# A change to a kernel

A Trainium2 kernel in raw Bass. Each change is traced through the code before it is run; then its result is given, and at the end why.

## The inputs

From the reference program:

~~~python
kernel_name = 'mk_sandwich_d2_jaxref_r8_a6b464'
~~~

The reference program's inputs, by name, type and shape:

~~~text
L0_attn_x: float32 [8, 256, 256]
L0_attn_Wq: float32 [256, 256]
L0_attn_Wk: float32 [256, 256]
L0_attn_Wv: float32 [256, 256]
L0_attn_Wo: float32 [256, 256]
L0_ffn_Wr: float32 [64, 256]
L0_ffn_router_bias: float32 [64]
L0_ffn_affinity: float32 [64, 4]
L0_ffn_te_W1: float32 [128, 256]
L0_ffn_te_b1: float32 [128]
L0_ffn_te_W2: float32 [4, 128]
L0_ffn_te_b2: float32 [4]
L0_ffn_Wg: float32 [64, 256, 64]
L0_ffn_Wu: float32 [64, 256, 64]
L0_ffn_Wd: float32 [64, 64, 256]
L0_ffn_Sg: float32 [2, 256, 256]
L0_ffn_Su: float32 [2, 256, 256]
L0_ffn_Sd: float32 [2, 256, 256]
L1_attn_Wq: float32 [128, 256]
L1_attn_Wk: float32 [128, 256]
L1_attn_Wv: float32 [256, 256]
L1_attn_Wog: float32 [256, 256]
L1_attn_Wig: float32 [8, 256]
L1_attn_big: float32 [8]
L1_attn_Wfg: float32 [8, 256]
L1_attn_bfg: float32 [8]
L1_attn_gamma: float32 [8, 32]
L1_attn_Wout: float32 [256, 256]
L1_ffn_w_gate: float32 [256, 1024]
L1_ffn_w_up: float32 [256, 1024]
L1_ffn_w_down: float32 [1024, 256]
~~~

## The kernel

This version passes the check below. Parts that the changes do not touch are left out, as marked.

~~~python
from contextlib import ExitStack
import numpy as np
import concourse.bass as bass
from concourse import mybir
ALU = mybir.AluOpType
ACT = mybir.ActivationFunctionType
AXX = mybir.AxisListType.X
F32 = mybir.dt.float32
F32R = mybir.dt.float32r
BF16 = mybir.dt.bfloat16
U32 = mybir.dt.uint32
P = 128
NB, T, D = 8, 256, 256
NT = NB * T // P
KC = D // P
NPASS = 2
NU = 2
NUNIT = NPASS * NU
H0, HD0 = 16, 16
H1, QK1, DV1 = 8, 16, 32
E, FE, TOPK, ND = 64, 64, 4, 4
NPAIR = E // 2
NSH = 4
NJ = NPAIR + NSH
RING = 4
BW = 2 * KC * P + D
NI = 8
STEPS = NUNIT * NI
CAP = 15.0
NEG = -3.0e38
LN_EPS, HEAD_EPS = 1e-5, 1e-6
class Chain:
    def __init__(self, eng, sem, base=0):
        self.eng, self.sem, self.base, self.n = eng, sem, base, 0
    def __call__(self, ins):
        self.n += 1
        ins.then_inc(self.sem, 1)
        self.eng.wait_ge(self.sem, self.base + self.n)
def build(nc, io, out):
    ctx = ExitStack()
    with ctx:
        def sb(name, shape, dt=F32):
            return ctx.enter_context(nc.sbuf_tensor(name, shape, dt))
        def sem(name):
            return ctx.enter_context(nc.semaphore(name))
        S = [ctx.enter_context(nc.psum_tensor(f"S{i}", [P, 512], F32)) for i in range(4)]
        T0 = ctx.enter_context(nc.psum_tensor("T0", [P, 512], F32))
        T1 = ctx.enter_context(nc.psum_tensor("T1", [P, 512], F32))
        Z = ctx.enter_context(nc.psum_tensor("Z", [P, 512], F32))
        O = ctx.enter_context(nc.psum_tensor("O", [P, 512], F32))
        TB = [T0, T1]
# ... lines 52 to 54 left out
        identb = sb("identb", [P, P], BF16)
        mask_ts = sb("mask_ts", [P, P], BF16)
# ... lines 57 to 69 left out
            def view(shape, dt=F32):
                n = int(np.prod(shape[1:]))
                words = n if dt in (F32, U32) else (n + 1) // 2
                v = arena[0:shape[0], at[0]:at[0] + words]
                at[0] += words
                assert at[0] * 4 <= nbytes, (name, at[0] * 4)
                if dt != F32:
                    v = v.bitcast(dt)
                if len(shape) == 3:
                    v = v.rearrange("p (a b) -> p a b", b=shape[2])
                if len(shape) == 4:
                    v = v.rearrange("p (a b c) -> p a b c", b=shape[2], c=shape[3])
                return v
            def rewind():
                at[0] = 0
            return view, rewind
        view, rewind = views("attn_w", 24 * 1024)
# ... lines 87 to 102 left out
        bfg15 = view([H1, 1])
        raw = sb("raw", [P, RING, BW])
        parts = sb("parts", [P, NI * 2 * BW + 4096], F32R)
        wpart = parts[:, 0:4 * BW].rearrange("p (a k w) -> p a k w", a=2, k=2)
        selE = parts[:, 4 * BW:4 * BW + E * FE].rearrange("p (e f) -> p e f", e=E)
        hp = parts[:, NI * 2 * BW:NI * 2 * BW + 2048].rearrange("p (m k t) -> p m k t", m=2, k=2)
        cpart = parts[:, NI * 2 * BW + 2048:]
        words = [0]
        def in_parts(n):
            words[0] += 2 * KC * n
            return parts[:, words[0] - 2 * KC * n:words[0]].rearrange("p (k c w) -> p k c w", k=2, c=KC)
        wq_p, wk_p, wv_p, wo_p, xn_p, z_p = (in_parts(n) for n in (512, 512, D, D, T, T))
        lastw = parts[:, 0:NI * 2 * BW].rearrange("p (n k w) -> p n k w", n=NI, k=2)
        hsp = parts[:, NI * 2 * BW:].rearrange("p (k j t) -> p k j t", k=2, j=4)
        te1 = sb("te1", [P, KC, P])
        te_b1 = sb("te_b1", [P, 1])
        te2 = sb("te2", [P, ND])
        te_b2 = sb("te_b2", [NB, ND])
        aff = sb("aff", [ND, E])
        rbias = sb("rbias", [P, E])
        lg_all = sb("lg_all", [P, NT, E])
        xmT = sb("xmT", [P, KC, NB])
        view, rewind = views("work", 42 * 1024)
        xn = view([P, 2, D])
        xnT = view([P, KC, T])
        tmp = view([P, 2, D])
        qT = view([P, 4, T])
        kT = view([P, 4, T])
        vpad = view([P, 2, H0, 2 * HD0])
        prob = [view([P, 2, 384]) for _ in range(3)]
        probT = [view([P, 2, 384]) for _ in range(2)]
        negmax = view([P, 2, H0])
        rowsum = view([P, 2, H0])
        xn2 = view([P, 2, D])
        xn2T = view([P, KC, T])
        rewind()
        tdx = view([ND, NB, P])
        eye2 = view([P, E])
        lg = view([P, NT, E])
        rsel = view([P, NT, E])
# ... lines 143 to 153 left out
        hf = [view([P, 512]) for _ in range(2)]
        tmp2 = view([P, 2, D])
        hb = view([P, 4, 512])
        ab = view([P, 4, 512])
        c1 = view([P, 1, 512], BF16)
        c2 = view([P, 2, 512], BF16)
        c3 = view([P, 3, 512], BF16)
        tallies = [view([P, 512], BF16) for _ in range(2)]
        rewind()
        view([P, 2, D])
        view([P, KC, T])
        view([P, 2, D])
        q1 = view([P, 2, T])
        k1 = view([P, 2, T])
        v1 = view([P, 2, H1, DV1 + 1])
        eo = view([P, 2, D])
        gi = view([H1, T])
        gf = view([H1, T])
        gls = view([H1, T])
        gF = view([H1, T])
        gm = view([H1, T])
        gAf = view([H1, T])
        gG = view([H1, T])
        ones1 = view([H1, T])
        gcol = view([P, 2, H1])
        em = view([P, 2, H1])
# ... lines 180 to 205 left out
        def hold(eng, name):
            eng.sem_inc(s[name], 1)
        def halves(bank):
            return bank[:].rearrange("p (a b) -> p a b", b=T)
        def bc(ap, shape):
            return ap.to_broadcast(shape)
# ... lines 212 to 224 left out
            def blocks(source, n, load):
                for j in range(n):
                    if not (isinstance(load, int) and load + j < RING):
                        sp.wait_ge(s["f_wl"], load + j - RING + 1)
                    sp.dma_start(raw[:, j % RING, :], source[j]).then_inc(s[f"w_raw{j % RING}"], 16)
# ... lines 230 to 241 left out
        def _(pool):
# ... lines 243 to 262 left out
            def ln_event(event, cp):
                pool.wait_ge(s["ln_mv"], event + 1)
                hold(pool, "turn_p")
                cp(pool.tensor_scalar(veps[:], mv[:, :, 1], LN_EPS, None, ALU.add))
                pool.tensor_tensor(rstd[:], veps[:], mhalf[:, 0:2], ALU.pow).then_inc(s["ln_rs"], 1)
# ... lines 268 to 282 left out
            def head_event(b, cp):
                pool.wait_ge(s["c_hv"], b + 1)
                hold(pool, "turn_p")
                cp(pool.tensor_scalar(hv, hv, 1.0 / DV1, HEAD_EPS, ALU.mult, ALU.add))
                pool.tensor_tensor(hv, hv, mhalf[:], ALU.pow).then_inc(s["c_hr"], 1)
# ... lines 288 to 304 left out
            for i in range(STEPS + 4):
                u, n = divmod(i, NI)
                if i >= 4:
                    k = i - 4
                    pool.wait_ge(s["d_hh"], k + 1)
                    pool.tensor_tensor(hsp[:, 1, k % 4, :], hb[:, k % 4, :], hsp[:, 0, k % 4, :],
                                       ALU.subtract).then_inc(s["d_hl"], 1)
                if i < STEPS and u and n in (5, 6):
                    ln_event(base + 2 * (u - 1) + n - 5, cp)
            for k in range(2):
                ln_event(base + 2 * (NUNIT - 1) + k, cp)
        @block.scalar
        def _(act):
            def input_copy(b):
                act.wait_ge(s["a_xt"], b + 1)
                act.activation(xn_p[:, 0], halves(O), ACT.Copy).then_inc(s["a_xtc"], 1)
            def query_copies(b, groups):
                for g in groups:
                    act.wait_ge(s["a_qk"], b * 4 + g + 1)
                    act.activation(qT[:, g, :], S[g][:, 0:T], ACT.Copy, scale=0.25).then_inc(s["a_q"], 1)
            def exponentials(b, u):
                act.wait_ge(s["a_mx"], b * 8 + u + 1)
                if u >= 3:
                    act.wait_ge(s["a_pt"], b * 8 + u - 2)
                for r in range(2):
                    h = 2 * u + r
                    bank = S[2 * (u % 2) + r]
                    act.activation(prob[u % 3][:, r, 0:128], bank[:, 0:128], ACT.Exp, bias=negmax[:, 0, h:h + 1],
                                   accum_out=rowsum[:, 0, h:h + 1])
                    last = act.activation(prob[u % 3][:, r, 128:384], bank[:, 128:384], ACT.Exp,
                                          bias=negmax[:, 1, h:h + 1], accum_out=rowsum[:, 1, h:h + 1])
                last.then_inc(s["a_exp"], 1)
            def next_input_copies(b):
                act.wait_ge(s["a_x2t"], b + 1)
                act.activation(xn2T, halves(O), ACT.Copy).then_inc(s["a_x2c"], 1)
                act.activation(xr[:, 0, :, bass.ds(b * T, T)], halves(O), ACT.Copy).then_inc(s["a_xall"], 1)
            def attention(b, first, last):
                for u in range(8):
                    exponentials(b, u)
                    if u == 4 and not first:
                        next_input_copies(b - 1)
                    if u == 6 and not last:
                        input_copy(b + 1)
                if not last:
                    query_copies(b + 1, range(4))
                act.wait_ge(s["a_pv"], b * 8 + 8)
                act.activation(z_p[:, 0], halves(Z), ACT.Copy).then_inc(s["a_ztc"], 1)
            act.wait_ge(s["w_a"], 80)
            for w, wp in ((wq0, wq_p), (wk0, wk_p), (wv0, wv_p), (wo0, wo_p)):
                act.activation(wp[:, 0], w, ACT.Copy).then_inc(s["a_wh"], 1)
            input_copy(0)
            query_copies(0, range(4))
# ... lines 357 to 362 left out
            act.wait_ge(s["w_te"], 96)
            act.activation(h1T[:], S[0][:, 0:NB], ACT.Gelu, bias=te_b1[:, 0:1], scale=1.0 / T).then_inc(s["t_h1c"], 1)
            act.wait_ge(s["t_sub"], 1)
            act.activation(td[:], tl[:], ACT.Exp).then_inc(s["t_exp"], 1)
            act.wait_ge(s["r_sub"], 1)
            act.activation(comb, lg, ACT.Exp).then_inc(s["r_exp"], 1)
            def high_weights(load, j):
                act.wait_ge(s[f"w_raw{j % RING}"], 16 * ((load + j) // RING + 1))
                if load + j >= 2:
                    act.wait_ge(s["f_blk"], load + j - 1)
                act.activation(wpart[:, j % 2, 0, :], raw[:, j % RING, :], ACT.Copy).then_inc(s["f_wh"], 1)
            def experts(p):
                for n in range(NU * NJ):
                    j, m = n // NU, n % NU
                    act.wait_ge(s["f_g"], p * NU * NJ + n + 1)
                    if p * NU * NJ + n >= 2:
                        act.wait_ge(s["f_h"], p * NU * NJ + n - 1)
                    act.activation(sgl[m], S[m][:], ACT.Silu).then_inc(s["f_sg"], 1)
                    act.wait_ge(s["f_h"], p * NU * NJ + n + 1)
                    act.activation(hp[:, m, 0, :], hf[m], ACT.Copy).then_inc(s["f_hh"], 1)
                    if m == 0 and p * NJ + j + 1 < NPASS * NJ:
                        high_weights(0, p * NJ + j + 1)
            high_weights(0, 0)
            for p in range(NPASS):
                experts(p)
                act.wait_ge(s["f_blk"], (p + 1) * NJ)
                for k, bank in enumerate((T0, T1, Z, O)):
                    if p:
                        act.wait_ge(s["f_added"], (p - 1) * 4 + k + 1)
                    act.activation(rows_sb[k], bank[:], ACT.Copy).then_inc(s["f_rows"], 1)
            def input_copy1(b):
                act.wait_ge(s["c_xt"], b + 1)
                act.activation(xnT, halves(T0), ACT.Copy).then_inc(s["c_xtc"], 1)
            def gate_functions(b):
                act.wait_ge(s["c_gt"], b + 1)
                act.activation(gi, T1[0:H1, 0:T], ACT.Tanh, bias=big15, scale=1.0 / CAP)
                act.activation(gf, T1[32:32 + H1, 0:T], ACT.Tanh, bias=bfg15, scale=1.0 / CAP).then_inc(s["c_tanh"], 1)
                act.wait_ge(s["c_tanh"], b + 1)
                act.activation(gf, gf, ACT.Exp, scale=-CAP).then_inc(s["c_ef"], 1)
                act.wait_ge(s["c_ef"], b + 1)
                act.activation(gls, gf, ACT.Ln, bias=1.0).then_inc(s["c_ls"], 1)
            def query_copies1(b):
                for g in range(2):
                    act.wait_ge(s["c_qk"], b * 2 + g + 1)
                    act.activation(q1[:, g, :], S[g][:, 0:T], ACT.Copy, scale=0.25).then_inc(s["c_q"], 1)
            def output_gate(b):
                act.wait_ge(s["c_vog"], b + 1)
                act.activation(eo, halves(S[3]), ACT.Exp, scale=-1.0).then_inc(s["c_eo"], 1)
                act.wait_ge(s["c_gcol"], b + 1)
                act.activation(em, T1[:, 16:32].rearrange("p (a b) -> p a b", b=H1), ACT.Exp,
                               scale=-1.0).then_inc(s["c_em"], 1)
            def final_input_copy(b):
                act.wait_ge(s["c_x4t"], b + 1)
                act.activation(xr[:, 0, :, bass.ds(b * T, T)], halves(T0), ACT.Copy).then_inc(s["c_xhi"], 1)
            def last_high_weights(n):
                act.wait_ge(s["w_ffn"], 16 * (n // RING + 1))
                act.activation(lastw[:, n, 0, :], raw[:, n % RING, :], ACT.Copy).then_inc(s["f_wh"], 1)
            def mlstm(b, first, last):
                for h in range(H1):
# ... lines 422 to 436 left out
                act.wait_ge(s["c_hoT"], b + 1)
                act.activation(hT, halves(T0), ACT.Copy).then_inc(s["c_hoTc"], 1)
                if not last:
                    output_gate(b + 1)
# ... lines 441 to 449 left out
            def silu(i):
                act.wait_ge(s["d_g"], i + 1)
                if i >= 2:
                    act.wait_ge(s["d_h"], i - 1)
                act.activation(sgl[i % 2], S[i % 2][:], ACT.Silu).then_inc(s["d_sg"], 1)
            def magnitudes(i):
                act.wait_ge(s["d_h"], i + 1)
                if i % 4 == 0 and i:
                    act.wait_ge(s["d_cmp"], i // 4)
                act.activation(ab[:, i % 4, :], hb[:, i % 4, :], ACT.Abs).then_inc(s["d_abs"], 1)
            def high_hidden(i):
                act.wait_ge(s["d_hs"], i + 1)
                if i >= 4:
                    act.wait_ge(s["d_dn"], i - 3)
                act.activation(hsp[:, 0, i % 4, :], hb[:, i % 4, :], ACT.Copy).then_inc(s["d_hh"], 1)
            silu(0)
            for i in range(STEPS + 3):
# ... lines 467 to 475 left out
        def _(pe):
            def transposes(src, bank):
                for t in range(2):
                    for c in range(KC):
                        last = pe.transpose(bank[:, c * T + t * P:c * T + (t + 1) * P], src[:, t, c * P:(c + 1) * P],
                                            ident[:])
                return last
            def project(dst, lhs, rhs, t):
                for c in range(KC):
                    last = pe.matmul(dst, lhs[:, c, t * P:(t + 1) * P], rhs[:, c, :], start=(c == 0), stop=(c == KC - 1))
                return last
# ... lines 487 to 490 left out
            def input_transposes(b):
                pe.wait_ge(s["a_xn"], b + 1)
                transposes(xn, O).then_inc(s["a_xt"], 1)
            def three(dst, a, b, start, stop):
                pe.matmul(dst, a(0), b(0), start=start, stop=False, skip_group_check=True)
                pe.matmul(dst, a(0), b(1), start=False, stop=False, skip_group_check=True)
                return pe.matmul(dst, a(1), b(0), start=False, stop=stop, skip_group_check=True)
            def project_parts(dst, lhs, rhs, t):
                for c in range(KC):
                    last = three(dst, lambda k: lhs[:, k, c, t * P:(t + 1) * P], lambda k: rhs[:, k, c, :],
                                 c == 0, c == KC - 1)
                return last
            def project_qk(b, g):
                if g == 0:
                    pe.wait_ge(s["a_xtl"], b + 1)
                for w, o in ((wq_p, 0), (wk_p, T)):
                    for c in range(KC):
                        last = three(S[g][:, o:o + T], lambda k: w[:, k, c, g * P:(g + 1) * P],
                                     lambda k: xn_p[:, k, c, :], c == 0, c == KC - 1)
                last.then_inc(s["a_qk"], 1)
            def project_v(b):
                for t in range(2):
                    last = project_parts(O[:, t * D:(t + 1) * D], xn_p, wv_p, t)
                last.then_inc(s["a_vps"], 1)
            def scores(b, u):
                if u >= 2:
                    pe.wait_ge(s["a_exp"], b * 8 + u - 1)
                for r in range(2):
                    h = 2 * u + r
                    g, p0 = h // 4, 32 * (h % 4)
                    bank = S[2 * (u % 2) + r]
                    q, k = qT[p0:p0 + HD0, g, :], kT[p0:p0 + HD0, g, :]
                    pe.matmul(bank[:, 0:128], q[:, 0:128], k[:, 0:128], start=True, stop=False)
                    pe.matmul(bank[:, 0:128], identb[:], mask_ts[:], start=False, stop=True)
                    pe.matmul(bank[:, 128:384], q[:, 128:256], k, start=True, stop=True)
                    last = pe.matmul(bank[:, 256:384], identb[:], mask_ts[:], start=False, stop=True,
                                     skip_group_check=True)
                last.then_inc(s["a_sc"], 1)
            def prob_transposes(b, u, first):
                pe.wait_ge(s["a_norm"], b * 8 + u + 1)
                if u >= 1:
                    pe.wait_ge(s["a_ptc"], b * 8 + u)
                elif not first:
                    pe.wait_ge(s["a_yr"], b)
                for r in range(2):
                    for c in range(3):
                        last = pe.transpose(TB[r][:, c * P:(c + 1) * P], prob[u % 3][:, r, c * P:(c + 1) * P],
                                            ident[:])
                last.then_inc(s["a_pt"], 1)
            def values(b, u):
                pe.wait_ge(s["a_ptc"], b * 8 + u + 1)
                p0, o = 32 * (u % 4), (u // 4) * T
                for r in range(2):
                    h, pt = 2 * u + r, probT[u % 2][:, r, :]
                    pe.matmul(Z[p0:p0 + 32, o:o + T], vpad[:, 0, h, :], pt[:, 0:256], start=(r == 0), stop=True,
                              skip_group_check=True)
                    last = pe.matmul(Z[p0:p0 + 32, o + 128:o + T], vpad[:, 1, h, :], pt[:, 256:384], start=False,
                                     stop=True, skip_group_check=True)
                last.then_inc(s["a_pv"], 1)
            def next_input_transposes(b):
                pe.wait_ge(s["a_xn2"], b + 1)
                transposes(xn2, O).then_inc(s["a_x2t"], 1)
            def router_logits(b):
                pe.wait_ge(s["a_xall"], b + 2)
                for t in range(2):
                    last = project(O[:, t * E:(t + 1) * E], xn2T, wr, t)
                last.then_inc(s["a_lg"], 1)
            def attention(b, first, last):
                pe.wait_ge(s["a_q"], b * 4 + 4)
                pe.wait_ge(s["a_k"], b * 4 + 4)
                for u in range(11):
                    if u < 8:
                        scores(b, u)
                    if u == 0:
                        pe.wait_ge(s["a_v"], b + 1)
                    if 2 <= u <= 9:
                        prob_transposes(b, u - 2, first)
                    if u == 4 and not first:
                        next_input_transposes(b - 1)
                    if u == 6 and not first:
                        router_logits(b - 1)
                    if u == 7 and not last:
                        if not first:
                            pe.wait_ge(s["a_lgc"], b)
                        input_transposes(b + 1)
                    if u >= 3:
                        values(b, u - 3)
                    if u == 8 and not last:
                        pe.wait_ge(s["a_exp"], b * 8 + 7)
                        project_qk(b + 1, 0)
                        project_qk(b + 1, 1)
                    if u == 9 and not last:
                        pe.wait_ge(s["a_exp"], b * 8 + 8)
                        project_qk(b + 1, 2)
                        project_qk(b + 1, 3)
                if not last:
                    project_v(b + 1)
                pe.wait_ge(s["a_ztl"], b + 1)
                for t in range(2):
                    last_mm = project_parts(T1[:, t * D:(t + 1) * D], z_p, wo_p, t)
                last_mm.then_inc(s["a_y"], 1)
# ... lines 592 to 622 left out
            ROWS = (T0, T1, Z, O)
            def gate_up(bank, which, w, tok):
                for c in range(KC):
                    o = (which * KC + c) * P
                    last = three(bank[:], lambda k: w[:, k, o:o + P], lambda k: xr[:, k, c, tok],
                                 c == 0, c == KC - 1)
                return last
            def rows_down(m, h, w, first, final):
                for t in range(4):
                    bank, o = ROWS[2 * m + t // 2], (t % 2) * D
                    last = three(bank[:, o:o + D], lambda k: h(k)[:, t * P:(t + 1) * P], w,
                                 first and t % 2 == 0, final)
                return last
# ... lines 636 to 652 left out
                def down_unit(n):
                    j, m = n // NU, n % NU
                    pe.wait_ge(s["f_hl"], p * NU * NJ + n + 1)
                    if p and j == 0:
                        pe.wait_ge(s["f_rows"], (p - 1) * 4 + 2 * m + 2)
                    last = rows_down(m, lambda k: hp[:, m, k, :], lambda k: wpart[:, j % 2, k, 2 * KC * P:BW],
                                     j == 0, j == NJ - 1)
                    if m == NU - 1:
                        last.then_inc(s["f_blk"], 1)
# ... lines 662 to 668 left out
            def input_transposes1(b):
                pe.wait_ge(s["c_xn"], b + 1)
                transposes(xn, T0).then_inc(s["c_xt"], 1)
            def gates(b):
                pe.wait_ge(s["c_xtc"], b + 1)
                for c in range(KC):
                    last = pe.matmul(T1[0:32 + H1, 0:T], wgates[:, c, :], xnT[:, c, :], start=(c == 0),
                                     stop=(c == KC - 1))
                last.then_inc(s["c_gt"], 1)
            def projections(b):
                for g in range(2):
                    for w, o in ((wq1, 0), (wk1, T)):
                        for c in range(KC):
                            last = pe.matmul(S[g][:, o:o + T], w[:, c, g * P:(g + 1) * P], xnT[:, c, :],
                                             start=(c == 0), stop=(c == KC - 1))
                    last.then_inc(s["c_qk"], 1)
                for t in range(2):
                    project(S[2][:, t * D:(t + 1) * D], xnT, wv1, t)
                    last = project(S[3][:, t * D:(t + 1) * D], xnT, wog1, t)
                last.then_inc(s["c_vog"], 1)
            def gate_columns(b):
                pe.wait_ge(s["c_gates"], b + 1)
                hold(pe, "turn_t")
                for i, src in enumerate((gG, gm)):
                    for t in range(2):
                        o = (2 * i + t) * H1
                        last = pe.transpose(T1[:, o:o + H1], src[:, t * P:(t + 1) * P], ident[0:H1, 0:H1])
                last.then_inc(s["c_gT"], 1)
            def scores1(b, h):
                if h >= 2:
                    pe.wait_ge(s["c_w"], b * H1 + h - 1)
                g, p0 = h // 4, 32 * (h % 4)
                q, k = q1[p0:p0 + QK1, g, :], k1[p0:p0 + QK1, g, :]
                sc, dc = S[h % 2], S[2 + h % 2]
                pe.matmul(sc[:, 0:256], k[:, 0:128], q, start=True, stop=True)
                pe.matmul(sc[:, 256:384], k[:, 128:256], q[:, 128:256], start=True, stop=True)
                for o, t0 in ((0, 0), (256, 128)):
                    pe.matmul(dc[:, o:o + 256 - t0], sel1[:, h, :], gA[:, t0:256], start=True, stop=True)
                    last = pe.matmul(dc[:, o:o + 128], identb[:], mask_st[:], start=False, stop=True,
                                     skip_group_check=True)
                last.then_inc(s["c_sd"], 1)
            def values1(b, h):
                pe.wait_ge(s["c_w"], b * H1 + h + 1)
                o = h * (DV1 + 1)
                w = wt[h % 2]
                pe.matmul(Z[:, o:o + 33], w[:, 0:128], v1[:, 0, h, :], start=True, stop=True)
                pe.matmul(O[:, o:o + 33], w[:, 128:256], v1[:, 0, h, :], start=True, stop=False)
                return pe.matmul(O[:, o:o + 33], w[:, 256:384], v1[:, 1, h, :], start=False, stop=True)
            def final_input_transposes(b):
                pe.wait_ge(s["c_xn4"], b + 1)
                transposes(xn4, T0).then_inc(s["c_x4t"], 1)
            def hidden(i):
                u, n = divmod(i, NI)
                if i >= 2:
                    pe.wait_ge(s["d_sg"], i - 1)
                tok = slice(u * 512, (u + 1) * 512)
                gate_up(S[i % 2], 0, lastw[:, n], tok).then_inc(s["d_g"], 1)
                if i >= 2:
                    pe.wait_ge(s["d_h"], i - 1)
                gate_up(S[2 + i % 2], 1, lastw[:, n], tok).then_inc(s["d_u"], 1)
            def mlstm(b, first, last):
                pe.wait_ge(s["c_q"], b * 2 + 2)
                pe.wait_ge(s["c_k"], b * 2 + 2)
                pe.wait_ge(s["c_v"], b + 1)
                pe.wait_ge(s["c_em"], b + 1)
# ... lines 734 to 750 left out
                else:
                    pe.wait_ge(s["f_wl"], NPASS * NJ + NI)
                    pe.wait_ge(s["c_xall"], 3)
                    hidden(0)
# ... lines 755 to 771 left out
            def down2(i):
                u, n = divmod(i, NI)
                pe.wait_ge(s["d_hl"], i + 1)
                if n == 0 and u >= 2:
                    pe.wait_ge(s["d_x"], u - 1)
                rows_down(u % 2, lambda k: hsp[:, k, n % 4, :], lambda k: lastw[:, n, k, 2 * KC * P:BW],
                          n == 0, n == NI - 1).then_inc(s["d_dn"], 1)
            for i in range(STEPS + 5):
                if 2 <= i < STEPS:
# ... lines 781 to 784 left out
        def _(dve):
            def ln_stats(srcs, event, ch):
                ln_moments(srcs, ch)
                dve.wait_ge(s["ln_rs"], event + 1)
            def ln_moments(srcs, ch):
                hold(dve, "turn_v")
                for t, src in enumerate(srcs):
                    last = dve.bn_stats(st[:, t, :], src)
                ch(last)
                hold(dve, "turn_v")
                for t in range(2):
                    last = dve.bn_aggr(mv[:, t, :], st[:, t, :])
                last.then_inc(s["ln_mv"], 1)
            def ln_apply(dsts, srcs):
                for t, (dst, src) in enumerate(zip(dsts, srcs)):
                    last = dve.tensor_scalar(dst, src, mv[:, t, 0:1], rstd[:, t:t + 1], ALU.subtract, ALU.mult)
                return last
            def tile(i):
                return x_sb[:, bass.ds(i, 1), :].squeeze(1)
            dve.wait_ge(s["x_in"], 16)
            def input_stats(b, ch):
                ln_moments([tile(2 * b + t) for t in range(2)], ch)
            def input_norm(b):
                dve.wait_ge(s["ln_rs"], event(b) + 1)
                ln_apply([xn[:, t, :] for t in range(2)], [tile(2 * b + t) for t in range(2)]).then_inc(s["a_xn"], 1)
            def input_low(b):
                dve.wait_ge(s["a_xtc"], b + 1)
                dve.tensor_tensor(xn_p[:, 1], halves(O), xn_p[:, 0], ALU.subtract).then_inc(s["a_xtl"], 1)
            def output_low(b):
                dve.wait_ge(s["a_ztc"], b + 1)
                dve.tensor_tensor(z_p[:, 1], halves(Z), z_p[:, 0], ALU.subtract).then_inc(s["a_ztl"], 1)
            def key_copies(b):
                for g in range(4):
                    dve.wait_ge(s["a_q"], b * 4 + g + 1)
                    dve.tensor_copy(kT[:, g, :], S[g][:, T:2 * T]).then_inc(s["a_k"], 1)
            def value_copy(b):
                dve.wait_ge(s["a_vps"], b + 1)
                for r in range(2):
                    last = dve.tensor_copy(
                        vpad[:, :, r::2, r * HD0:(r + 1) * HD0].rearrange("p t h e -> p (t h) e"),
                        O[:].rearrange("p (t h r e) -> p (t h) r e", t=2, r=2, e=HD0)[:, :, r, :])
                last.then_inc(s["a_v"], 1)
            def maxima(b, u):
                dve.wait_ge(s["a_sc"], b * 8 + u + 1)
                for r in range(2):
                    h = 2 * u + r
                    bank = S[2 * (u % 2) + r]
                    dve.tensor_reduce(negmax[:, 0, h:h + 1], bank[:, 0:128], AXX, ALU.max, negate=True)
                    last = dve.tensor_reduce(negmax[:, 1, h:h + 1], bank[:, 128:384], AXX, ALU.max, negate=True)
                last.then_inc(s["a_mx"], 1)
            def normalise(b, u, ch):
                dve.wait_ge(s["a_exp"], b * 8 + u + 1)
                sums = rowsum[:, :, 2 * u:2 * u + 2]
                ch(dve.reciprocal(sums, sums))
                for r in range(2):
                    h, pr = 2 * u + r, prob[u % 3][:, r, :]
                    dve.tensor_scalar(pr[:, 0:128], pr[:, 0:128], rowsum[:, 0, h:h + 1], None, ALU.mult)
                    last = dve.tensor_scalar(pr[:, 128:384], pr[:, 128:384], rowsum[:, 1, h:h + 1], None, ALU.mult)
                last.then_inc(s["a_norm"], 1)
            def copies(b, u):
                dve.wait_ge(s["a_pt"], b * 8 + u + 1)
                for r in range(2):
                    last = dve.tensor_copy(probT[u % 2][:, r, :], TB[r][:, 0:384])
                last.then_inc(s["a_ptc"], 1)
            def output_stats(b, ch):
                dve.wait_ge(s["a_y"], b + 1)
                ln_moments([T1[:, t * D:(t + 1) * D] for t in range(2)], ch)
            def output_norm(b, ch):
                dve.wait_ge(s["ln_rs"], post_event(b) + 1)
                ch(ln_apply([tmp[:, t, :] for t in range(2)], [T1[:, t * D:(t + 1) * D] for t in range(2)]))
                dve.sem_inc(s["a_yr"], 1)
            def residual(b, ch):
                both = x_sb[:, bass.ds(2 * b, 2), :]
                ch(dve.tensor_tensor(both, both, tmp, ALU.add))
                ln_moments([tile(2 * b + t) for t in range(2)], ch)
            def next_input_norm(b):
                dve.wait_ge(s["ln_rs"], post_event(b) + 2)
                ln_apply([xn2[:, t, :] for t in range(2)], [tile(2 * b + t) for t in range(2)]).then_inc(s["a_xn2"], 1)
            def next_input_low(b):
                dve.wait_ge(s["a_x2c"], b + 1)
                dve.tensor_reduce(xmT[:, :, bass.ds(b, 1)], xn2T, AXX, ALU.add).then_inc(s["a_xm"], 1)
                dve.wait_ge(s["a_xall"], b + 2)
                dve.tensor_tensor(xr[:, 1, :, bass.ds(b * T, T)], xn2T, xr[:, 0, :, bass.ds(b * T, T)],
                                  ALU.subtract).then_inc(s["a_xlo"], 1)
            def router_copy(b):
                dve.wait_ge(s["a_lg"], b + 1)
                dve.tensor_copy(lg_all[:, bass.ds(2 * b, 2), :],
                                O[:, 0:2 * E].rearrange("p (t e) -> p t e", e=E)).then_inc(s["a_lgc"], 1)
            def event(b):
                return b if isinstance(b, int) and b == 0 else 3 * b - 2
            def post_event(b):
                return 3 * b + (1 if isinstance(b, int) and b == NB - 1 else 2)
            def attention(b, first, last):
                ch = Chain(dve, s["cha"], A_LINKS(b))
                for u in range(11):
                    if u == 0 and not first:
                        output_stats(b - 1, ch)
                    if u == 7 and not first:
                        router_copy(b - 1)
                    if u < 8:
                        maxima(b, u)
                    if u == 1 and not first:
                        output_norm(b - 1, ch)
                    if 1 <= u <= 8:
                        normalise(b, u - 1, ch)
                    if u == 2 and not first:
                        residual(b - 1, ch)
                    if u == 3 and not first:
                        next_input_norm(b - 1)
                    if u == 5 and not last:
                        input_stats(b + 1, ch)
                    if u == 6 and not last:
                        input_norm(b + 1)
                    if u == 6 and not first:
                        next_input_low(b - 1)
                    if 2 <= u <= 9:
                        copies(b, u - 2)
                    if u == 7 and not last:
                        input_low(b + 1)
                if not last:
                    key_copies(b + 1)
                    value_copy(b + 1)
                output_low(b)
                return ch.n
# ... lines 909 to 912 left out
            for i, (w, wp) in enumerate(((wq0, wq_p), (wk0, wk_p), (wv0, wv_p), (wo0, wo_p))):
                dve.wait_ge(s["a_wh"], i + 1)
                dve.tensor_tensor(wp[:, 1], w, wp[:, 0], ALU.subtract).then_inc(s["a_wl"], 1)
            input_low(0)
            key_copies(0)
            dve.wait_ge(s["const_done"], 1)
            value_copy(0)
            def A_LINKS(b):
                return 0 if isinstance(b, int) and b == 0 else 9 + (b - 1) * 13
# ... lines 922 to 940 left out
            ch(dve.reciprocal(tm[:], tm[:]))
            dve.tensor_scalar(td[:], td[:], tm[:, 0:1], None, ALU.mult).then_inc(s["t_td"], 1)
            dve.wait_ge(s["t_tT"], 1)
            dve.tensor_copy(tdx, bc(S[2][0:ND, 0:NB].unsqueeze(2), [ND, NB, P])).then_inc(s["t_tx"], 1)
# ... lines 945 to 958 left out
            ch(dve.tensor_copy(topf, topi))
            dve.tensor_tensor(lg, lg, bc(rmx.unsqueeze(2), [P, NT, E]), ALU.subtract).then_inc(s["r_sub"], 1)
            iob = bc(iota[:].unsqueeze(1), [P, NT, E])
            for k in range(TOPK):
# ... lines 963 to 971 left out
            ch(dve.reciprocal(rS, rS))
            dve.tensor_tensor(comb, comb, bc(rS.unsqueeze(2), [P, NT, E]), ALU.mult).then_inc(s["r_comb"], 1)
            dve.wait_ge(s["sel_done"], 1)
            dve.tensor_copy(selE[:], bc(eye2.unsqueeze(2), [P, E, FE]))
# ... lines 976 to 981 left out
            def rows_stats(p, k, ch):
                dve.wait_ge(s["f_rows"], 4 * p + k + 1)
                ln_moments([rows_sb[k][:, t * D:(t + 1) * D] for t in range(2)], ch)
            def rows_add(p, k, event, scratch, ch):
                dve.wait_ge(s["ln_rs"], event + 1)
                ch(ln_apply([scratch[:, t, :] for t in range(2)], [rows_sb[k][:, t * D:(t + 1) * D] for t in range(2)]))
                rows = x_sb[:, 8 * p + 2 * k:8 * p + 2 * k + 2, :]
                ch(dve.tensor_tensor(rows, rows, scratch, ALU.add))
                dve.sem_inc(s["f_added"], 1)
            def low_weights(load, j):
                dve.wait_ge(s["f_wh"], load + j + 1)
                dve.tensor_tensor(wpart[:, j % 2, 1, :], raw[:, j % RING, :], wpart[:, j % 2, 0, :],
                                  ALU.subtract).then_inc(s["f_wl"], 1)
            ch = Chain(dve, s["chb"])
            low_weights(0, 0)
            for p in range(NPASS):
                for n in range(NU * NJ):
# ... lines 999 to 1004 left out
                    dve.wait_ge(s["f_u"], i + 1)
                    dve.tensor_tensor(hf[m], sgl[m], S[2][:], ALU.mult).then_inc(s["f_h"], 1)
                    dve.wait_ge(s["f_hh"], i + 1)
                    dve.tensor_tensor(hp[:, m, 1, :], hf[m], hp[:, m, 0, :], ALU.subtract).then_inc(s["f_hl"], 1)
                    if m == 0 and p * NJ + j + 1 < NPASS * NJ:
                        low_weights(0, p * NJ + j + 1)
# ... lines 1011 to 1022 left out
            def input_stats1(b, ch):
                ln_moments([tile(2 * b + t) for t in range(2)], ch)
            def input_norm1(b):
                dve.wait_ge(s["ln_rs"], base + (event(b) if not isinstance(b, int) or b else -4) + 1)
                ln_apply([xn[:, t, :] for t in range(2)], [tile(2 * b + t) for t in range(2)]).then_inc(s["c_xn"], 1)
            def scans(b, ch):
                dve.wait_ge(s["c_ls"], b + 1)
                dve.tensor_scalar(gi, gi, CAP, None, ALU.mult)
                ch(dve.tensor_scalar(gls, gls, -1.0, None, ALU.mult))
                dve.tensor_tensor_scan(gF, ones1, gls, 0.0, ALU.mult, ALU.add)
                ch(dve.tensor_tensor_scan(gm, gls, gi, 0.0, ALU.add, ALU.max))
            def gate_rows(b, ch):
                ch(dve.tensor_tensor(gAf, gF, gm, ALU.subtract))
                ch(dve.tensor_copy(gA[0:H1, :], gAf))
                dve.tensor_tensor(gA[32:32 + H1, :], gAf, gA[0:H1, :], ALU.subtract)
                dve.tensor_tensor(gG, gi, gF, ALU.subtract).then_inc(s["c_gates"], 1)
            def gate_columns(b):
                dve.wait_ge(s["c_gT"], b + 1)
                dve.tensor_copy(gcol, T1[:, 0:16].rearrange("p (a b) -> p a b", b=H1)).then_inc(s["c_gcol"], 1)
            def key_value_copies(b):
                for g in range(2):
                    dve.wait_ge(s["c_q"], b * 2 + g + 1)
                    dve.tensor_copy(k1[:, g, :], S[g][:, T:2 * T]).then_inc(s["c_k"], 1)
                dve.wait_ge(s["c_vog"], b + 1)
                dve.tensor_copy(v1[:, :, :, 0:DV1].rearrange("p t h e -> p (t h) e"),
                                S[2][:].rearrange("p (h e) -> p h e", e=DV1)).then_inc(s["c_v"], 1)
            def output_gate(b, t, ch):
                if t == 0:
                    dve.wait_ge(s["c_eo"], b + 1)
                    ch(dve.tensor_scalar(eo, eo, 1.0, None, ALU.add))
                ch(dve.reciprocal(eo[:, t, :], eo[:, t, :]))
                if t:
                    ch(dve.tensor_tensor(eo, eo, bc(gam.unsqueeze(1), [P, 2, D]), ALU.mult))
            def output_stats1(b, ch):
                dve.wait_ge(s["c_y"], b + 1)
                ln_moments([T0[:, t * D:(t + 1) * D] for t in range(2)], ch)
            def output_norm1(b, ch):
                dve.wait_ge(s["ln_rs"], base + post_event(b) + 1)
                ch(ln_apply([tmp[:, t, :] for t in range(2)], [T0[:, t * D:(t + 1) * D] for t in range(2)]))
            def residual1(b, ch):
                res = x_sb[:, bass.ds(2 * b, 2), :]
                ch(dve.tensor_tensor(res, res, tmp, ALU.add))
                ln_moments([tile(2 * b + t) for t in range(2)], ch)
            def final_input_norm(b):
                dve.wait_ge(s["ln_rs"], base + post_event(b) + 2)
                ln_apply([xn4[:, t, :] for t in range(2)], [tile(2 * b + t) for t in range(2)]).then_inc(s["c_xn4"], 1)
            def final_input_low(b):
                dve.wait_ge(s["c_xhi"], b + 1)
                dve.tensor_tensor(xr[:, 1, :, bass.ds(b * T, T)], halves(T0), xr[:, 0, :, bass.ds(b * T, T)],
                                  ALU.subtract).then_inc(s["c_xall"], 1)
            def weights1(b, h):
                dve.wait_ge(s["c_dec"], b * H1 + h + 1)
                dve.tensor_tensor(wt[h % 2], dec[h % 2], S[h % 2][:, 0:384], ALU.mult).then_inc(s["c_w"], 1)
            def last_low_weights(n):
                dve.wait_ge(s["f_wh"], NPASS * NJ + n + 1)
                dve.tensor_tensor(lastw[:, n, 1, :], raw[:, n % RING, :], lastw[:, n, 0, :],
                                  ALU.subtract).then_inc(s["f_wl"], 1)
            def mlstm(b, ch, first, last):
                for h in range(H1):
# ... lines 1082 to 1130 left out
                dve.wait_ge(s["c_hr"], b + 1)
                dve.tensor_tensor(hnf, hcf, bc(hv.unsqueeze(2), [P, 16, DV1]), ALU.mult).then_inc(s["c_ho"], 1)
                if not last:
                    gate_columns(b + 1)
# ... lines 1135 to 1159 left out
            def product(i):
                dve.wait_ge(s["d_sg"], i + 1)
                dve.wait_ge(s["d_u"], i + 1)
                if i >= 4:
                    dve.wait_ge(s["d_hl"], i - 3)
                dve.tensor_tensor(hb[:, i % 4, :], sgl[i % 2], S[2 + i % 2][:], ALU.mult).then_inc(s["d_h"], 1)
            def compare(dst, j, i):
                dve.wait_ge(s["d_abs"], i - i % 4 + j + 1)
                return dve.tensor_tensor(dst, ab[:, 0:j, :], bc(ab[:, j:j + 1, :], [P, j, 512]), ALU.is_ge)
# ... lines 1169 to 1173 left out
            def sparsify(i):
                (a, b_, op), (c, op2), keep, least = rules[i % 4]
                tally = tallies[i % 2]
                if i >= 2:
                    dve.wait_ge(s["d_hs"], i - 1)
                ch(dve.tensor_tensor(tally, a, b_, op))
                ch(dve.tensor_tensor(tally, tally, c, op2))
                dve.scalar_tensor_tensor(hb[:, i % 4, :], tally, least, hb[:, i % 4, :],
                                         keep, ALU.mult).then_inc(s["d_hs"], 1)
            ROWS = (T0, T1, Z, O)
            def unit_stats(u, k):
                if k == 0:
                    dve.wait_ge(s["d_dn"], NI * (u + 1))
                bank = ROWS[2 * (u % 2) + k]
                ln_moments([bank[:, t * D:(t + 1) * D] for t in range(2)], ch)
            def unit_residual(u, k):
                bank, rows = ROWS[2 * (u % 2) + k], x_sb[:, 4 * u + 2 * k:4 * u + 2 * k + 2, :]
                dve.wait_ge(s["ln_rs"], base + 2 * u + k + 1)
                ch(ln_apply([tmp2[:, t, :] for t in range(2)], [bank[:, t * D:(t + 1) * D] for t in range(2)]))
                ch(dve.tensor_tensor(rows, rows, tmp2, ALU.add))
                if k:
                    dve.sem_inc(s["d_x"], 1)
# ... lines 1196 to 1224 left out
    def kmajor(w):
        return np.ascontiguousarray(w.reshape(KC, P, -1).transpose(1, 0, 2))
    def heads(w, n, k):
        wt = np.zeros((D, n, 32), w.dtype)
        wt[:, :, :k] = w.T.reshape(D, n, k)
        return kmajor(wt.reshape(D, n * 32))
    def blocks(g, u, d):
        n = g.shape[1] // P
        gu = [w.reshape(KC, P, n, P).transpose(2, 1, 0, 3).reshape(n, P, KC * P) for w in (g, u)]
        return np.concatenate(gu + [d.reshape(n, P, D)], axis=2)
# ... lines 1235 to 1256 left out
def kernel(**inputs):
    import concourse.bacc as bacc
    from concourse.bass_utils import run_bass_kernel_spmd
    nc = bacc.Bacc("TRN2", target_bir_lowering=False, num_devices=1)
    arrays, io = {}, {}
    for name, v in _laid_out({k: np.asarray(v) for k, v in inputs.items()}).items():
        arrays[f"in_{name}"] = np.ascontiguousarray(v)
        io[name] = nc.dram_tensor(f"in_{name}", v.shape, mybir.dt.from_np(v.dtype), kind="ExternalInput").ap()
    out = nc.dram_tensor("out", (NB * T, D), F32, kind="ExternalOutput").ap()
    build(nc, io, out)
    r = run_bass_kernel_spmd(nc, [arrays], core_ids=[0])
    return r.results[0]["out"].reshape(NB, T, D)
~~~

## The check

Each version is built for the chip and then run in the instruction-level simulator with its race detector on. The run must end, and the outputs must be finite and agree with the reference within bounds. A version can fail by a data race, a semaphore race, a deadlock, NaN or inf, wrong values, a read of memory that it has not written, or a refusal by the build. The simulator fills memory that was never written with NaN and refuses most reads of bytes that still belong to an earlier tile.

## Change 1, to the kernel above

~~~diff
--- before.py
+++ after.py
@@ -112,6 +112,10 @@
             words[0] += 2 * KC * n
             return parts[:, words[0] - 2 * KC * n:words[0]].rearrange("p (k c w) -> p k c w", k=2, c=KC)
         wq_p, wk_p, wv_p, wo_p, xn_p, z_p = (in_parts(n) for n in (512, 512, D, D, T, T))
+        qk_at = parts[:, NI * 2 * BW - 4096:]
+        q0, k0 = (qk_at[:, i * 2048:(i + 1) * 2048].rearrange("p (k g t) -> p k g t", k=2, g=4) for i in range(2))
+        q1, k1 = (qk_at[:, 4096 + i * 1024:4096 + (i + 1) * 1024].rearrange("p (k g t) -> p k g t", k=2, g=2)
+                  for i in range(2))
         lastw = parts[:, 0:NI * 2 * BW].rearrange("p (n k w) -> p n k w", n=NI, k=2)
         hsp = parts[:, NI * 2 * BW:].rearrange("p (k j t) -> p k j t", k=2, j=4)
         te1 = sb("te1", [P, KC, P])
@@ -126,8 +130,6 @@
         xn = view([P, 2, D])
         xnT = view([P, KC, T])
         tmp = view([P, 2, D])
-        qT = view([P, 4, T])
-        kT = view([P, 4, T])
         vpad = view([P, 2, H0, 2 * HD0])
         prob = [view([P, 2, 384]) for _ in range(3)]
         probT = [view([P, 2, 384]) for _ in range(2)]
@@ -163,8 +165,6 @@
         view([P, 2, D])
         view([P, KC, T])
         view([P, 2, D])
-        q1 = view([P, 2, T])
-        k1 = view([P, 2, T])
         v1 = view([P, 2, H1, DV1 + 1])
         eo = view([P, 2, D])
         gi = view([H1, T])
@@ -321,7 +321,8 @@
             def query_copies(b, groups):
                 for g in groups:
                     act.wait_ge(s["a_qk"], b * 4 + g + 1)
-                    act.activation(qT[:, g, :], S[g][:, 0:T], ACT.Copy, scale=0.25).then_inc(s["a_q"], 1)
+                    act.activation(q0[:, 0, g, :], S[g][:, 0:T], ACT.Copy, scale=0.25)
+                    act.activation(k0[:, 0, g, :], S[g][:, T:2 * T], ACT.Copy).then_inc(s["a_q"], 1)
             def exponentials(b, u):
                 act.wait_ge(s["a_mx"], b * 8 + u + 1)
                 if u >= 3:
@@ -404,7 +405,8 @@
             def query_copies1(b):
                 for g in range(2):
                     act.wait_ge(s["c_qk"], b * 2 + g + 1)
-                    act.activation(q1[:, g, :], S[g][:, 0:T], ACT.Copy, scale=0.25).then_inc(s["c_q"], 1)
+                    act.activation(q1[:, 0, g, :], S[g][:, 0:T], ACT.Copy, scale=0.25)
+                    act.activation(k1[:, 0, g, :], S[g][:, T:2 * T], ACT.Copy).then_inc(s["c_q"], 1)
             def output_gate(b):
                 act.wait_ge(s["c_vog"], b + 1)
                 act.activation(eo, halves(S[3]), ACT.Exp, scale=-1.0).then_inc(s["c_eo"], 1)
@@ -519,10 +521,10 @@
                     h = 2 * u + r
                     g, p0 = h // 4, 32 * (h % 4)
                     bank = S[2 * (u % 2) + r]
-                    q, k = qT[p0:p0 + HD0, g, :], kT[p0:p0 + HD0, g, :]
-                    pe.matmul(bank[:, 0:128], q[:, 0:128], k[:, 0:128], start=True, stop=False)
-                    pe.matmul(bank[:, 0:128], identb[:], mask_ts[:], start=False, stop=True)
-                    pe.matmul(bank[:, 128:384], q[:, 128:256], k, start=True, stop=True)
+                    q, k = q0[p0:p0 + HD0, :, g, :], k0[p0:p0 + HD0, :, g, :]
+                    three(bank[:, 0:128], lambda i: q[:, i, 0:128], lambda i: k[:, i, 0:128], True, True)
+                    pe.matmul(bank[:, 0:128], identb[:], mask_ts[:], start=False, stop=True, skip_group_check=True)
+                    three(bank[:, 128:384], lambda i: q[:, i, 128:256], lambda i: k[:, i, :], True, True)
                     last = pe.matmul(bank[:, 256:384], identb[:], mask_ts[:], start=False, stop=True,
                                      skip_group_check=True)
                 last.then_inc(s["a_sc"], 1)
@@ -556,10 +558,10 @@
                     last = project(O[:, t * E:(t + 1) * E], xn2T, wr, t)
                 last.then_inc(s["a_lg"], 1)
             def attention(b, first, last):
-                pe.wait_ge(s["a_q"], b * 4 + 4)
-                pe.wait_ge(s["a_k"], b * 4 + 4)
                 for u in range(11):
                     if u < 8:
+                        if u % 2 == 0:
+                            pe.wait_ge(s["a_k"], b * 4 + u // 2 + 1)
                         scores(b, u)
                     if u == 0:
                         pe.wait_ge(s["a_v"], b + 1)
@@ -698,10 +700,10 @@
                 if h >= 2:
                     pe.wait_ge(s["c_w"], b * H1 + h - 1)
                 g, p0 = h // 4, 32 * (h % 4)
-                q, k = q1[p0:p0 + QK1, g, :], k1[p0:p0 + QK1, g, :]
+                q, k = q1[p0:p0 + QK1, :, g, :], k1[p0:p0 + QK1, :, g, :]
                 sc, dc = S[h % 2], S[2 + h % 2]
-                pe.matmul(sc[:, 0:256], k[:, 0:128], q, start=True, stop=True)
-                pe.matmul(sc[:, 256:384], k[:, 128:256], q[:, 128:256], start=True, stop=True)
+                three(sc[:, 0:256], lambda i: k[:, i, 0:128], lambda i: q[:, i, :], True, True)
+                three(sc[:, 256:384], lambda i: k[:, i, 128:256], lambda i: q[:, i, 128:256], True, True)
                 for o, t0 in ((0, 0), (256, 128)):
                     pe.matmul(dc[:, o:o + 256 - t0], sel1[:, h, :], gA[:, t0:256], start=True, stop=True)
                     last = pe.matmul(dc[:, o:o + 128], identb[:], mask_st[:], start=False, stop=True,
@@ -816,7 +818,8 @@
             def key_copies(b):
                 for g in range(4):
                     dve.wait_ge(s["a_q"], b * 4 + g + 1)
-                    dve.tensor_copy(kT[:, g, :], S[g][:, T:2 * T]).then_inc(s["a_k"], 1)
+                    dve.scalar_tensor_tensor(q0[:, 1, g, :], S[g][:, 0:T], 0.25, q0[:, 0, g, :], ALU.mult, ALU.subtract)
+                    dve.tensor_tensor(k0[:, 1, g, :], S[g][:, T:2 * T], k0[:, 0, g, :], ALU.subtract).then_inc(s["a_k"], 1)
             def value_copy(b):
                 dve.wait_ge(s["a_vps"], b + 1)
                 for r in range(2):
@@ -1042,7 +1045,8 @@
             def key_value_copies(b):
                 for g in range(2):
                     dve.wait_ge(s["c_q"], b * 2 + g + 1)
-                    dve.tensor_copy(k1[:, g, :], S[g][:, T:2 * T]).then_inc(s["c_k"], 1)
+                    dve.scalar_tensor_tensor(q1[:, 1, g, :], S[g][:, 0:T], 0.25, q1[:, 0, g, :], ALU.mult, ALU.subtract)
+                    dve.tensor_tensor(k1[:, 1, g, :], S[g][:, T:2 * T], k1[:, 0, g, :], ALU.subtract).then_inc(s["c_k"], 1)
                 dve.wait_ge(s["c_vog"], b + 1)
                 dve.tensor_copy(v1[:, :, :, 0:DV1].rearrange("p t h e -> p (t h) e"),
                                 S[2][:].rearrange("p (h e) -> p h e", e=DV1)).then_inc(s["c_v"], 1)
~~~

### Trace

1. The hunks, in order.
- Views of `parts`: `q0`, `k0` in `qk_at` from word `NI * 2 * BW - 4096`; `q1`, `k1` from 4096 words later.
- Work arena: `qT`, `kT` (1024 words each) and the old `q1`, `k1` (512 each) go, so later views move down.
- ACT `query_copies`: writes `q0[:, 0]` and `k0[:, 0]` from `S[g]`; `a_q` sits on the second.
- ACT `query_copies1`: the same for `q1`, `k1`, `c_q`.
- PE `scores`: `three` over F32R parts; the mask matmul gains `skip_group_check`.
- PE `attention`: the waits `a_q >= b*4+4` and `a_k >= b*4+4` go; for even `u` there is `a_k >= b*4 + u//2 + 1`.
- PE `scores1`: `three` twice.
- DVE `key_copies` and `key_value_copies`: low parts of q and k, then `a_k` or `c_k`.

2. Placement. BW = 2·2·128 + 256 = 768, so NI·2·BW = 12288, and `parts` has 16384 words. `in_parts` takes 4·(512+512+256·4) = 8192 words, [0, 8192). `q0` is [8192, 10240), `k0` is [10240, 12288), `q1` is [12288, 13312), `k1` is [13312, 14336). `wpart` is [0, 3072) and `selE` is [3072, 7168). Nothing live in attention overlaps `q0` or `k0`. `lastw` covers them later, in the mLSTM phase, when they are dead.

3. Do `q1`, `k1` collide with `hp`, which is also [12288, 14336)? ACT reaches `query_copies1` after `experts` and after `act.wait_ge(s["f_blk"], (p + 1) * NJ)`, with `f_blk` on the last down matmul that reads `hp`. DVE's low write of `q1` waits for `c_q`, which follows that. `cpart` starts at 14336. `hsp` covers `q1` too, but it is written only in the final loop, after `d_hs`. That closes.

4. The arena. `vpad` moves to 1536, `prob` to 2560, `probT` to 4864, and `xn2T` ends at 7488, where it ended at 9536. Space shrinks. The aliases with the second, third and fourth layouts change, and lines 143 to 153 and 180 to 205 are left out, so those overlaps cannot be listed fully. The printed handoffs order much of this: `lg_all` is copied only after `a_lg`, which follows the last matmul reading `xn2T`, and `a_ztl` follows `a_pv`, so `probT` is finished. No fault is established here.

5. Operands. DVE `scalar_tensor_tensor(q0[:, 1, g, :], S[g][:, 0:T], 0.25, q0[:, 0, g, :], ...)` has one PSUM input and one SBUF input; the Trainium skill allows one tensor input from PSUM. All start at partition 0. The result is 0.25·S − high, the correct low part; `k0` likewise. The high parts are written by ACT before `a_q`, for which DVE waits. `a_q` sits on the second of two ACT instructions, and the Trainium skill gives ACT a strict FIFO queue.

6. PSUM flags in `scores`. `three(bank[:, 0:128], ..., True, True)` starts once, adds twice, then the mask adds. The next `three` on 128:384 has start=True, which clears the bank's bits, but the first region has had all its additions. Its two further products add, then the mask adds on 256:384. In `scores1` the second `three` comes after the first region is complete. Values are sound if the inputs are intact.

7. Per-group waits. `scores(b, u)` uses heads 2u and 2u+1, so g = u//2. For u=0 the wait is `a_k >= 4b+1`, for u=2 `4b+2`, for u=6 `4b+4`. DVE raises `a_k` after both low parts and waited for `a_q`, so the reads of `q0`, `k0` are covered without an own wait on `a_q`.

8. Those removed waits also guarded the banks. Which banks does `scores` write? `bank = S[2 * (u % 2) + r]`: u=0 writes S[0] and S[1]; u=1 writes S[2] and S[3]. Yet `S[1]` holds the projected q and k of group 1 until ACT has run both copies for g=1 and DVE both subtractions. After `a_k` = 4b+1 only S[0] has been read completely. Does anything else hold u=0 back from S[1]?

9. Case b ≥ 1. At the end of block b−1, PE waits `a_ztl >= b`. DVE raises that in `output_low(b-1)`, placed after `key_copies(b)` and `value_copy(b)`. So all four groups of block b have been read before PE enters `attention(b)`. The gap is closed for these blocks.

10. Case b = 0. There is no earlier block, so no `a_ztl` wait. DVE order is `input_low(0)`, `key_copies(0)`, wait `const_done`, `value_copy(0)`. `input_low(0)` allows the projections (`a_xtl`), and `key_copies(0)` follows them. `project_v(0)` needs only `xn_p`, the weights and O. PE then waits `a_k >= 1` and issues u=0, r=1 into S[1][:, 0:128]. At `a_k` = 1 DVE has finished g=0 only; it still must read S[1] for g=1, whose completion makes `a_k` = 2. ACT may be reading S[1] as well. `pe.wait_ge(s["a_v"], b + 1)` would imply all copies, but it stands after `scores(b, 0)`. It protects u=1 and its banks S[2], S[3], and not u=0.

11. Could a left-out PE line before `attention(0, ...)` hold it? Lines 592 to 622 are not printed, and the preamble is among them. The printed `project_qk` and `project_v` contain no wait on `a_k` or `a_v`, and the old `a_k` wait at the head of `attention` was the one that served this purpose. An unseen line is not counted. On the printed lines the access is unordered: a PE write and ACT or DVE reads on the same bank and quadrants. The Trainium skill (PSUM page) names that a bank collision, and the bytes overlap too, so group 1's q and k could be overwritten before DVE takes its low parts.

12. The remaining places. For b+1, ACT rewrites `q0` only after `a_qk`, which PE raises at u=8 or 9, after `scores(b, 7)`. The mLSTM side keeps `c_q` and `c_k` at `b * 2 + 2`, so its four banks are fully read before `scores1`. No wait cycle appears: `a_k` >= 1 comes from DVE, which depends only on ACT and the projections.

13. Weighing. The first fault met is step 10: in the first block, the score matmul into S[1] is released by group 0's count while group 1's projection in S[1] still has readers. A race detector should report it before any comparison of values. The arena aliases are a lesser, unresolved risk of the same kind. The forecast is a data race on bank S[1].

Verdict before the run: it fails with a data race (chance of passing: 8 in 100).

### Result

The version failed with a data race.

~~~text
PsumBankConflict: PSUM bank conflict (core 0): PE WRITE(S1) and the earlier Activation READ(S1) both use PSUM bank 1, partitions 0-31, and nothing orders them: the earlier instruction is Activation instruction #9 and engine PE is only synchronized with Activation instructions through #7.
Prior Instruction I-524 : ACT Activation out=[dt.float32r@parts_set+10496:[[16384, 128], [1, 256]]] in=[dt.float32@S1_set+256:[[512, 128], [1, 256]], 0, 1, 0] func=ActivationFunctionType.Copy  update:S[a_q]++1
Current Instruction I-2266 :  PE Matmult out=[dt.float32@S1_set:[[512, 128], [1, 128]]] in=[dt.float32r@parts_set+534528:[[16384, 16], [1, 128]], dt.float32r@parts_set+532480:[[16384, 16], [1, 128]]] start_tensor_calc=True stop_tensor_calc=False tile_size=(32, 128) tile_position=(32, 0) 
~~~

## Trying a fix

Step 10 found this: the PE write at `parts_set+534528`, tile row 32, is head 1 of `u=0` into `S1`; Activation #9 reads `S1_set+256` into `k0`, group 1, and PE's order reaches only #7, group 0. The first wait must count two groups.

~~~diff
--- before.py
+++ after.py
@@ -562,5 +562,5 @@
                     if u < 8:
                         if u % 2 == 0:
-                            pe.wait_ge(s["a_k"], b * 4 + u // 2 + 1)
+                            pe.wait_ge(s["a_k"], b * 4 + min(u // 2 + 2, 4))
                         scores(b, u)
                     if u == 0:
~~~

At `u=0` the count becomes `b * 4 + 2`, so ACT and DVE have finished with `S[0]` and `S[1]`. Before `u=1` the `a_v` wait follows all four groups, covering `S[2]` and `S[3]`. The cap of 4 avoids waiting for a count of the next block, hence no deadlock. The mLSTM waits are already complete. The main remaining risk is a hidden race from the shifted work arena, whose views are partly unprinted. Chance of passing: 77 in 100.

The patched version passed the check.

The pass confirms the two-group count for `u=0`; the patched version was not run on a chip. In the message, `parts_set+534528` is an operand that the matmul reads, `k0` at partition 32; the write itself goes to `S1`. The patch cures the fault: in block 0, `u=0` now also waits for group 1, while groups 2 and 3 may still be in progress. From block 1 on, the count at `u=0` adds no order, since the `a_ztl` wait already follows all four groups. The counts at `u=2`, `u=4` and `u=6` add no order, since `a_v` after `scores(b, 0)` already follows all four groups. No printed place needs the same repair.

## Why change 1 failed

The deciding rule, in the message and in step 11, is that two engines may not use one bank and quadrant unordered. Before the change, `pe.wait_ge(s["a_k"], b * 4 + 4)` at the head of `attention` kept the score matmuls out of every S bank that still held projections. A chip is exposed too (not run): a collision corrupts reads, and the score write covers S1[:, 0:128] before group 1's q has surely been read.

The trace in hindsight. The forecast was right. Step 10 decided it, after step 8 asked which banks the per-group wait frees; step 9 correctly limited the fault to block 0.

Step 12 has a false reason: "keeps `c_q` and `c_k` at `b * 2 + 2`, so its four banks are fully read". Those counts cover only S[0] and S[1]. S[2] is held by `pe.wait_ge(s["c_v"], b + 1)` and S[3] by `pe.wait_ge(s["c_em"], b + 1)`, since ACT reads S[3] for `eo` before it writes `em`.

Step 11 set aside left-out PE lines; the message shows that none of them ordered this pair. Step 4 left the moved arena open for want of lines; the patched version keeps that layout and passed, so the check finds no fault there.

To carry over. When a wait for all groups is split into per-group waits, match each new count to the PSUM banks that the next instructions write as well as to the operands they read, and trace the first block separately, where no earlier block's handoff stands in.
